# A change to a kernel

A Trainium2 kernel in raw Bass. Each change is traced through the code before it is run; then its result is given, and at the end why.

## The inputs

The reference program's inputs, by name, type and shape:

~~~text
L0_attn_x: float32 [2, 2048, 256]
L0_attn_Wq: float32 [256, 256]
L0_attn_bq: float32 [256]
L0_attn_Wk: float32 [256, 256]
L0_attn_bk: float32 [256]
L0_attn_Wv: float32 [256, 256]
L0_attn_bv: float32 [256]
L0_attn_Wo: float32 [256, 256]
L0_attn_bo: float32 [256]
L0_ffn_w1: float32 [8, 256, 128]
L0_ffn_b1: float32 [8, 128]
L0_ffn_w2: float32 [8, 128, 256]
L0_ffn_b2: float32 [8, 256]
L0_ffn_centroids: float32 [8, 256]
L0_ffn_w_route: float32 [8, 256]
L0_c: float32 [2, 256]
L0_wmod: float32 [256, 1536]
~~~

## The kernel

This version passes the check below. Parts that the changes do not touch are left out, as marked.

~~~python
import math
import concourse.bass as bass
from concourse import mybir
from contextlib import ExitStack
F32 = mybir.dt.float32
F32R = mybir.dt.float32r
ALU = mybir.AluOpType
ACT = mybir.ActivationFunctionType
AXX = mybir.AxisListType.X
P = 128
LN_EPS = 1e-5
DEN_EPS = 1e-6
NORM_EPS2 = 1e-24
GATE_MIN = 0.25
class Unit:
    def __init__(self, it, h, n_units, per_batch):
        self.it, self.h, self.n_units, self.per_batch = it, h, n_units, per_batch
    def plus(self, d):
        k = self.h + d
        return Unit(self.it + k // 2 if k // 2 else self.it, k % 2, self.n_units, self.per_batch)
    def __bool__(self):
        return not isinstance(self.it, int) or 0 <= 2 * self.it + self.h < self.n_units
    def nth(self, i):
        return isinstance(self.it, int) and 2 * self.it + self.h == i
    def count(self, n=1, c=0):
        return self.it * (2 * n) + (self.h * n + c)
    def tile(self, t):
        return self.it * 4 + (2 * self.h + t)
    def batch(self):
        return self.it // (self.per_batch // 2)
def wait(eng, sem, value):
    if isinstance(value, int) and value <= 0:
# ... lines 33 to 39 stand in the diff
    NE, _, HID = w1.shape
    NC = E // P
    NT = S // P
    NU = NT // 2
    UPB = NU // B
    D = 16
    NH = E // D
    assert NC == 2 and HID == P and NE == 8 and B == 2 and UPB % 2 == 0 and NU >= 8
    NP = NE // 2
    ctx = ExitStack()
    with ctx:
        def sb(name, shape, dt=F32):
            return ctx.enter_context(nc.sbuf_tensor(name, shape, dt))
        def sem(name):
            return ctx.enter_context(nc.semaphore(name))
        def unit(u):
            return Unit(u // 2, u % 2, NU, UPB)
        def pipeline(eng, step, start, loop_from, loop_to, stop=NU):
            for u in range(start, loop_from):
                step(unit(u))
            with eng.Fori(loop_from // 2, loop_to // 2) as it:
                for h in range(2):
                    step(Unit(it, h, NU, UPB))
            for u in range(loop_to, stop):
                step(unit(u))
# ... lines 65 to 67 left out
        ones_r = sb("ones_r", [P, P], F32R)
        ones_f = ones_r[:, :].bitcast(F32)
# ... lines 70 to 72 left out
        c_sb = sb("c_sb", [P, NC, B])
        c_exp = sb("c_exp", [P, NC, B])
        c_den = sb("c_den", [P, NC, B])
        c_rec = sb("c_rec", [P, NC, B])
        c_silu = sb("c_silu", [P, NC, B])
        early = sb("early", [P, NC * 6 * E])
        wmod_sb = early[:, :].rearrange("p (c n) -> p c n", c=NC)
# ... lines 80 to 83 left out
        mod_col = sb("mod_col", [P, 4, B])
        mod_row = sb("mod_row", [P, B, 5, E])
# ... lines 86 to 89 left out
        wqkv_hi, wqkv_lo = (setup_r[:, i * n_qkv:(i + 1) * n_qkv].rearrange("p (c n) -> p c n", c=NC) for i in range(2))
        wqkv_raw = q_sb[:, 0:NC * 3, :].rearrange("p (c k) e -> p c (k e)", c=NC)
        m_hi = sb("m_hi", [P, B, NC, E], F32R)
        m_lo = sb("m_lo", [P, B, NC, E], F32R)
# ... lines 94 to 98 left out
        bqk_raw, bo_raw = setup_f[0:33, 0:2 * E], setup_f[0:B, 2 * E:3 * E]
        b2_raw = setup_f[0:NE, 3 * E:4 * E]
        mod_of = setup_f[0:B, 4 * E:8 * E].rearrange("b (k e) -> b k e", k=4)
        ga_bo = hid_g[0:B, 0, 0, :]
        bqk_t = setup_r[0:33, 2 * n_qkv:2 * n_qkv + 2 * E]
        b2_t = setup_r[0:NE, 2 * n_qkv + 2 * E:2 * n_qkv + 3 * E]
        gate_sign, gate_abs, gate_size = (q_sb[0:B, 8 + 2 * k:10 + 2 * k, :] for k in range(3))
        bqk_r = sb("bqk_r", [P, 2 * E], F32R)
        cols_sb = sb("cols_sb", [P, NC * 2 * NE + NC + NE])
        route_raw = cols_sb[:, 0:NC * 2 * NE].rearrange("p (c n) -> p c n", c=NC)
        bv_sb = cols_sb[:, NC * 2 * NE:NC * 2 * NE + NC]
        b1_sb = cols_sb[:, NC * 2 * NE + NC:]
# ... lines 111 to 119 left out
        b2_r = sb("b2_r", [P, E], F32R)
        route_r = sb("route_r", [P, NC, 4 * NE], F32R)
        cent_sq = sb("cent_sq", [P, NC, NE])
# ... lines 123 to 132 left out
        tr_hi = sb("tr_hi", [P, 2, NC, 2 * P], F32R)
        tr_lo = sb("tr_lo", [P, 2, NC, 2 * P], F32R)
# ... lines 135 to 139 left out
        k_sum = sb("k_sum", [P, B, E])
        kv_acc = sb("kv_acc", [P, B, NC, 64])
        ksum_row = sb("ksum_row", [P, B, E])
# ... lines 143 to 155 left out
        bank = [ctx.enter_context(nc.psum_tensor(f"bank{i}", [P, 512], F32)) for i in range(8)]
        chunks = "p (c n) -> p c n"
        mod_dram = nc.dram_tensor("mod_dram", (B, 5, E), F32, kind="Internal").ap()
        g_dram = nc.dram_tensor("g_dram", (2, NE, 2 * P), F32, kind="Internal").ap()
        xn = bank[7][:, :].rearrange("p (t e) -> p t e", t=2)
        lgT = bank[1][0:4 * NE, 0:2 * P]
        lg = bank[1][:, 2 * P:2 * P + 8 * NE].rearrange("p (t k) -> p t k", t=2)
        scratch = bank[1][:, 2 * P + 8 * NE:]
# ... lines 164 to 176 stand in the diff
        cent_done = sem("cent_done"); cent_n2_ready = sem("cent_n2_ready"); cent_ready = sem("cent_ready")
        cent_sq_ready = sem("cent_sq_ready"); route_step = sem("route_step"); route_ready = sem("route_ready")
        b2_split = sem("b2_split"); b2_ready = sem("b2_ready")
        w_hi_done = sem("w_hi_done"); w_ready = sem("w_ready")
        a_bo = sem("a_bo")
        bqk_step = sem("bqk_step"); bqk_ready = sem("bqk_ready")
        a_st = sem("a_st"); a_eps = sem("a_eps"); a_stats = sem("a_stats"); a_pow = sem("a_pow"); a_rstd = sem("a_rstd")
        a_xn = sem("a_xn"); a_tp = sem("a_tp"); a_hf = sem("a_hf"); a_hi = sem("a_hi"); a_lo = sem("a_lo")
        a_qk = sem("a_qk"); a_v = sem("a_v"); a_exp = sem("a_exp"); a_vs = sem("a_vs"); a_neg = sem("a_neg")
        a_fm = sem("a_fm"); a_kst = sem("a_kst"); a_kv = sem("a_kv"); a_acc = sem("a_acc")
        f_ksum = sem("f_ksum"); f_ksrow = sem("f_ksrow"); f_step = sem("f_step"); f_kvm = sem("f_kvm")
        f_m = sem("f_m"); f_m_read = sem("f_m_read"); f_ready = sem("f_ready")
        o_prod = sem("o_prod"); o_den = sem("o_den"); o_z = sem("o_z"); o_qz = sem("o_qz"); o_tp = sem("o_tp")
        o_hi = sem("o_hi"); o_lo = sem("o_lo"); o_y = sem("o_y"); o_x1 = sem("o_x1")
        e_st = sem("e_st"); e_stats = sem("e_stats"); e_eps = sem("e_eps"); e_pow = sem("e_pow")
        e_rstd = sem("e_rstd"); e_xn = sem("e_xn"); e_xc = sem("e_xc")
        e_h = sem("e_h"); e_sq = sem("e_sq"); e_n2 = sem("e_n2"); e_rn = sem("e_rn")
        e_tp = sem("e_tp"); e_hi = sem("e_hi"); e_lo = sem("e_lo")
        e_route = sem("e_route"); e_lgn = sem("e_lgn"); e_gstep = sem("e_gstep"); e_cos = sem("e_cos"); e_logit = sem("e_logit"); e_gnat = sem("e_gnat")
        e_top = sem("e_top"); e_shift = sem("e_shift"); e_gexp = sem("e_gexp"); e_gT = sem("e_gT"); e_gThi = sem("e_gThi"); e_gThi2 = sem("e_gThi2"); e_gTr = sem("e_gTr")
        g_put = sem("g_put"); g_got = [sem(f"g_got{p}") for p in range(NP)]
        e_f1 = sem("e_f1"); e_gelu = sem("e_gelu"); e_mul = sem("e_mul")
        e_hhi = sem("e_hhi"); e_hlo = sem("e_hlo"); e_hlo_v = sem("e_hlo_v")
        e_f2 = sem("e_f2"); e_yg = sem("e_yg"); e_y = sem("e_y")
        last_f2 = sem("last_f2"); last_scaled = sem("last_scaled"); last_y = sem("last_y")
        met_v = sem("met_v"); met_g = sem("met_g"); met_s = sem("met_s")
# ... lines 203 to 206 left out
        def lo_made(u, p):
            if p < 0:
                u, p = u.plus(-1), p + NP
            if u.nth(NU - 1) or u.nth(NU - 2):
                return e_hlo_v, u.count(NP, p + 1) - NP * (NU - 2)
            return e_hlo, u.count(NP, p + 1)
        def sums(u, t):
            return bank[7 * t][:, 0:E] if u.nth(NU - 1) else bank[6][:, t * E:(t + 1) * E]
        def kv_bank(u):
            return bank[2] if u.nth(NU - 1) else bank[6 + u.h]
# ... lines 217 to 221 left out
        def _(sp):
            def load_x(it, h):
                t = it * 4 + 2 * h
                wait(sp, x_in[h], it * 16)
                sp.dma_start(x_sb[:, bass.ds(t, 2), :], x_tiles[:, bass.ds(t, 2), :]).then_inc(x_in[h], 16)
            x_tiles = x.rearrange("(t p) e -> p t e", p=P)
            out_tiles = out.rearrange("(t p) e -> p t e", p=P)
            def load_wmod(k):
                cols_k = slice(k * 2 * E, (k + 1) * 2 * E)
# ... lines 231 to 237 stand in the diff
            load_x(1, 0)
            load_x(1, 1)
            sp.dma_start(w1_raw[:, 0, :, :], w1[:, 0:P, :].rearrange("e p j -> p e j")).then_inc(d_w, 16)
# ... lines 241 to 252 stand in the diff
                wait(sp, e_y, u.count(1, 1))
                sp.dma_start(out_tiles[:, bass.ds(u.tile(0), 2), :],
                             x_sb[:, bass.ds(u.tile(0), 2), :]).then_inc(y_out[u.h], 16)
            def put_gates(u):
                wait(sp, e_gT, u.count(1, 1))
                sp.dma_start(g_dram[u.h, :, :], gT_f[0:NE, u.h, :]).then_inc(g_put, 16)
            def spread_gates(u, p):
                if p == 0:
                    wait(sp, g_put, u.count(16, 16))
                wait(sp, e_mul, u.count(NP, p + 1 - NP))
                sp.dma_start(g_bc[:, p, :, :], g_dram[u.h, 2 * p:2 * p + 2, :].partition_broadcast(P))\
# ... lines 264 to 274 left out
            pipeline(sp, step_e, -1, 2, NU - 2)
            for t in range(2):
                sp.wait_ge(last_y, t + 1)
                sp.dma_start(out_tiles[:, NT - 2 + t, :], x_sb[:, NT - 2 + t, :]).then_inc(y_out[1], 16)
            sp.wait_ge(y_out[0], 16 * (NU // 2))
            sp.wait_ge(y_out[1], 16 * (NU // 2 + 1))
        @block.gpsimd
        def _(pool):
            gp = nc.gpsimd
            gp.memset(ident[:, :], 0.0).then_inc(const_step, 1)
            gp.memset(head_mask[:, :], 1.0).then_inc(const_step, 1)
            gp.memset(minus_half[:, :], -0.5)
            gp.memset(euler[:, :], math.e)
            pool.wait_ge(const_step, 2)
            gp.affine_select(out=ident[:, :], in_=ident[:, :], compare_op=ALU.not_equal, fill=1.0,
                             base=0, pattern=[[-1, P]], channel_multiplier=1).then_inc(const_step, 1)
            heads = head_mask[:, :].rearrange("p (h d) -> p h d", d=D)
            gp.affine_select(out=heads, in_=heads, compare_op=ALU.is_ge, fill=0.0,
                             base=0, pattern=[[-D, P // D], [0, D]], channel_multiplier=1).then_inc(const_step, 1)
            pool.wait_ge(const_step, 4)
            gp.affine_select(out=heads, in_=heads, compare_op=ALU.is_ge, fill=0.0,
                             base=D - 1, pattern=[[D, P // D], [0, D]], channel_multiplier=-1)\
              .then_inc(const_ready, 1)
            gp.memset(k_sum[:, :, :], 0.0).then_inc(a_kst, 1)
            def make_rstd(u, eps, power, done):
                h = u.h
                gp.tensor_scalar(neg_mean[:, h, :], mv[:, h, :, 0], -1.0, None, ALU.mult)
                gp.tensor_scalar(var_eps[:, h, :], mv[:, h, :, 1], LN_EPS, None, ALU.add).then_inc(eps, 1)
                wait(pool, eps, u.count(1, 1))
                gp.tensor_tensor(rstd[:, h, :], var_eps[:, h, :], minus_half[:, 0:2], ALU.pow).then_inc(power, 1)
                wait(pool, power, u.count(1, 1))
                gp.tensor_tensor(neg_mr[:, h, :], neg_mean[:, h, :], rstd[:, h, :], ALU.mult).then_inc(done, 1)
# ... lines 307 to 310 left out
            def split_lo(u):
# ... lines 312 to 314 left out
                gp.tensor_tensor(tr_lo[:, h, :, :], tr_f[:, h, :, :], tr_hi[:, h, :, :].bitcast(F32), ALU.subtract)\
                  .then_inc(a_lo, 1)
            def add_ksum(u):
                b = u.batch()
                for t in range(2):
                    wait(pool, a_fm, u.count(2, t + 1))
                    wait_alone(pool, met_g, a_kst, u.count(2, t + 1))
                    add = gp.tensor_tensor(k_sum[:, b, :], k_sum[:, b, :], k_sb[:, u.h, t, :], ALU.add)
                    add.then_inc(a_kst, 1)
            def add_bo(u):
                wait_alone(pool, met_g, a_xn, u.count(1, 1))
                xt = x_sb[:, bass.ds(u.tile(0), 2), :]
                gp.tensor_tensor(xt, xt, of_batch(mod_row[:, :, 4, :], u.batch()).to_broadcast([P, 2, E]), ALU.add)\
                  .then_inc(a_bo, 1)
            def step_a(u):
                if u.plus(2):
                    rstd_a(u.plus(2))
                if u.plus(1):
                    split_lo(u.plus(1))
                if u.plus(-1):
                    add_ksum(u.plus(-1))
                if u.nth(2):
# ... lines 337 to 356 stand in the diff
                    pool.wait_ge(f_ksrow, 1)
                if u.nth(5):
                    pool.wait_ge(f_ksrow, B)
                wait_alone(pool, met_g, o_z, u.count(1, 0))
                q4 = q_sb[:, bass.ds(u.tile(0), 2), :].rearrange("p t (h d) -> p t h d", d=D)
                ks = of_batch(ksum_row, u.batch()).rearrange("p o (h d) -> p o h d", d=D).to_broadcast([P, 2, NH, D])
                gp.tensor_tensor(prod[:, :, 0:D].rearrange("p (t h) d -> p t h d", t=2), q4, ks, ALU.mult)\
                  .then_inc(o_prod, 1)
            def make_qz(u):
# ... lines 366 to 370 left out
                gp.tensor_tensor(n4, q4, z4, ALU.mult).then_inc(o_qz, 1)
            def rstd_e(u):
                wait(pool, e_stats, u.count(1, 1))
                if u.nth(0):
# ... lines 375 to 377 left out
            def norm_e(u):
                wait(pool, e_lgn, u.count(1, -1))
                wait_alone(pool, met_g, e_sq, u.count(2, 2))
                gp.tensor_scalar(h_n2[:, u.h, :], h_n2[:, u.h, :], NORM_EPS2, None, ALU.max).then_inc(e_n2, 1)
                wait(pool, e_n2, u.count(1, 1))
                gp.tensor_tensor(h_rn[:, u.h, :], h_n2[:, u.h, :], minus_half[:, 0:2], ALU.pow)\
                  .then_inc(e_rn, 1)
            def lo_e(u, p):
                if u.nth(NU - 1) or u.nth(NU - 2):
# ... lines 387 to 389 left out
                gp.tensor_tensor(hid_lo[:, p, :, :], hid_g[:, p % 2, :, :], hid_hi[:, p, :, :].bitcast(F32),
                                 ALU.subtract).then_inc(e_hlo, 1)
            def exp_gates(u):
                wait(pool, e_top, u.count(1, 1))
                gp.tensor_tensor(second_by[:, :], top[:, :, 1], top[:, :, 0], ALU.subtract).then_inc(e_shift, 1)
                wait(pool, e_shift, u.count(1, 1))
                gp.tensor_tensor(g_second[:, :], euler[:, :], second_by[:, :], ALU.pow).then_inc(e_gexp, 1)
            def add_experts(u):
                wait_alone(pool, met_g, e_yg, u.count(1, 1))
                xt = x_sb[:, bass.ds(u.tile(0), 2), :]
                gp.tensor_tensor(xt, xt, y_g[:, :, :], ALU.add).then_inc(e_y, 1)
            def lo_gates(u):
                if not u.plus(-1) or u.nth(NU - 1):
# ... lines 403 to 408 left out
                gp.tensor_tensor(gT_r[32:32 + NE, u.h, :], gT_f[0:NE, u.h, :], gT_r[0:NE, u.h, :].bitcast(F32),
                                 ALU.subtract).then_inc(e_gTr, 1)
            def step_e(u):
# ... lines 412 to 434 left out
                if u.nth(-1):
                    for j in (3, 2, 1):
                        add_bo(unit(NU - j))
            def normalise_centroids():
                pool.wait_ge(cent_n2_ready, 1)
                gp.tensor_tensor(cent_rn[:, :], cent_n2[:, :], minus_half[:, :], ALU.pow).then_inc(cent_ready, 1)
            step_a(u0)
            step_a(unit(1))
            step_a(unit(2))
            normalise_centroids()
            pipeline(gp, step_a, 3, 4, NU - 4, NU - 2)
            pool.wait_ge(f_ksrow, 1)
            gp.memset(prod[:, :, D:D + 1], DEN_EPS)
            make_prod(u0)
            step_a(unit(NU - 2))
            make_qz(u0)
            make_prod(unit(1))
            make_qz(unit(1))
            step_a(unit(NU - 1))
            rstd_e(u0)
# ... lines 455 to 457 left out
            make_prod(unit(3))
            add_bo(unit(NU - 4))
            norm_e(u0)
            rstd_e(unit(1))
            pipeline(gp, step_e, -1, 2, NU - 6)
        @block.scalar
# ... lines 464 to 473 stand in the diff
            def normalise(u):
                wait(act, a_rstd, u.count(1, 1))
                wait(act, a_tp, u.count(1, -1))
                for t in range(2):
                    last = ac.activation(nat[:, u.h, t, :], x_sb[:, u.tile(t), :], ACT.Identity,
                                         bias=neg_mr[:, u.h, t:t + 1], scale=rstd[:, u.h, t:t + 1])
                last.then_inc(a_xn, 1)
            def modulate(u, b):
# ... lines 482 to 484 left out
                for c in range(NC):
                    last = ac.activation(tr_f[:, u.h, c, :], tp[:, c, :], ACT.Identity,
                                         bias=of_batch(mod_col[:, c, :], b), scale=of_batch(mod_col[:, 2 + c, :], b))
                last.then_inc(a_hf, 1)
            def negative_part(u, t):
                wait(act, a_qk, u.count(2, t + 1))
                ac.activation(e_sb[:, t, :], bank[2 + t][:, :], ACT.Relu, scale=-1.0).then_inc(a_neg, 1)
            def exp_qk(u, t):
                wait(act, a_neg, u.count(2, t + 1))
                ac.activation(e_sb[:, t, :], e_sb[:, t, :], ACT.Exp, scale=-1.0).then_inc(a_exp, 1)
            def keep_v(u):
                wait(act, a_v, u.count(1, 1))
                wait(act, a_kv, u.count(1, -1))
                ac.activation(v_sb[:, u.h, :, :].rearrange("p t e -> p (t e)"), bank[4 + u.h][:, :], ACT.Copy)\
                  .then_inc(a_vs, 1)
            def step_a(u):
                negative_part(u, 0)
                if u.plus(1):
                    modulate(u.plus(1), u.plus(1).batch())
                exp_qk(u, 0)
                negative_part(u, 1)
                exp_qk(u, 1)
                if u.plus(2):
                    normalise(u.plus(2))
                if not u.nth(NU - 1):
# ... lines 510 to 518 stand in the diff
            def hi_o(u):
                wait(act, o_tp, u.count(1, 1))
                wait(act, o_y, u.count(1, 0))
                ac.activation(qz_hi[:, :, :].rearrange("p c n -> p (c n)"), bank[0][:, :], ACT.Copy).then_inc(o_hi, 1)
            def normalise_e(u):
                wait(act, e_rstd, u.count(1, 1))
                if u.nth(0):
                    act.wait_ge(a_acc, NU - 1)
                wait(act, e_h, u.count(1, 0))
                for t in range(2):
                    last = ac.activation(xn[:, t, :], x_sb[:, u.tile(t), :], ACT.Identity,
                                         bias=neg_mr[:, u.h, t:t + 1], scale=rstd[:, u.h, t:t + 1])
                last.then_inc(e_xn, 1)
            def square(u):
                wait(act, e_h, u.count(1, 1))
                wait(act, e_rn, u.count(1, -1))
                for t in range(2):
                    wait(act, e_sq, u.count(2, t))
                    ac.activation(sq[:, :], nat[:, u.h, t, :], ACT.Square,
                                  accum_out=h_n2[:, u.h, t:t + 1]).then_inc(e_sq, 1)
            def hi_e(u):
                wait(act, e_tp, u.count(1, 1))
                wait(act, e_f1, u.count(NP, -NP))
                ac.activation(tr_hi[:, u.h, :, :].rearrange("p c n -> p (c n)"), bank[0][:, :], ACT.Copy)\
                  .then_inc(e_hi, 1)
            def keep_gates(u):
                wait(act, e_gT, u.count(1, 1))
                wait(act, e_f2, u.count(NP, 1 - 2 * NP))
                ac.activation(gT_r[0:NE, u.h, :], gT_f[0:NE, u.h, :], ACT.Copy).then_inc(e_gThi, 1)
                ac.activation(gT_r[64:64 + NE, u.h, :], gT_f[0:NE, u.h, :], ACT.Copy).then_inc(e_gThi2, 1)
            def gelu(u, p):
                wait(act, e_f1, u.count(NP, p + 1))
                for j in range(2):
                    e = 2 * p + j
                    half = bank[2 + p][:, 2 * P * j:2 * P * (j + 1)]
                    last = ac.activation(half, half, ACT.Gelu, bias=b1_sb[:, e:e + 1])
                last.then_inc(e_gelu, 1)
            def hi_hid(u, p):
                wait(act, e_mul, u.count(NP, p + 1))
                wait(act, e_f2, u.count(NP, p + 1 - NP))
                ac.activation(hid_hi[:, p, :, :].rearrange("p j n -> p (j n)"),
                              hid_g[:, p % 2, :, :].rearrange("p j n -> p (j n)"), ACT.Copy).then_inc(e_hhi, 1)
# ... lines 561 to 584 left out
            pipeline(ac, step_a, 0, 2, NU - 4, NU - 1)
            hi_o(u0)
            step_a(unit(NU - 1))
            hi_o(unit(1))
            keep_v(unit(NU - 1))
            normalise_e(u0)
            square(u0)
            hi_e(u0)
            pipeline(ac, step_e, -1, 2, NU - 4)
        @block.tensor
        def _(pe):
            te = nc.tensor
            def mm3(out_ap, l_hi, l_lo, r_hi, r_lo, start, stop, shared=False):
                te.matmul(out_ap, l_hi, r_hi, start=start, stop=False, skip_group_check=shared)
                te.matmul(out_ap, l_hi, r_lo, start=False, stop=False, skip_group_check=shared)
                return te.matmul(out_ap, l_lo, r_hi, start=False, stop=stop, skip_group_check=shared)
            def transposes(of, to):
                dst = to[:, :].rearrange(chunks, c=NC)
                for c in range(NC):
                    for t in range(2):
                        last = te.transpose(dst[:, c, t * P:(t + 1) * P], of[:, t, c * P:(c + 1) * P],
                                            ident[:, :])
                return last
            def tp_a(u):
                wait(pe, a_xn, u.count(1, 1))
                wait(pe, a_hf, u.count(1, -1))
                if u.nth(NU - 2):
                    pe.wait_ge(f_ksrow, 1)
                if u.nth(NU - 1):
                    pe.wait_ge(f_m_read, 1)
                transposes(nat[:, u.h, :, :], bank[u.h]).then_inc(a_tp, 1)
            def qk(u, t):
                h = u.h
                if t == 0:
# ... lines 619 to 633 stand in the diff
                    for c in range(NC):
                        last = mm3(bank[4 + h][:, t * E:(t + 1) * E], tr_hi[:, h, c, tok], tr_lo[:, h, c, tok],
                                   wqkv_hi[:, c, 2 * E:3 * E], wqkv_lo[:, c, 2 * E:3 * E], c == 0, c == NC - 1)
                last.then_inc(a_v, 1)
            def kv(u):
                h = u.h
# ... lines 640 to 647 stand in the diff
                            f = slice(c * P + half, c * P + half + 64)
                            last = te.matmul(kv_bank(u)[half:half + 64, c * 64:(c + 1) * 64], v_sb[:, h, t, f],
                                             k_sb[:, h, t, f], start=(t == 0), stop=(t == 1))
# ... lines 651 to 663 stand in the diff
                for c in range(NC):
                    last = te.matmul(bank[5][:, k * B:(k + 1) * B], wmod_sb[:, c, k * P:(k + 1) * P],
                                     c_silu[:, c, :], start=(c == 0), stop=(c == NC - 1))
            last.then_inc(modcol_done, 1)
            pe.wait_ge(const_ready, 1)
# ... lines 669 to 689 stand in the diff
            def make_m(b, to):
                pe.wait_ge(f_kvm, b + 1)
                for c in range(NC):
                    last = te.matmul(to[:, c * E:(c + 1) * E], kv_m[:, c, :], wo_sb[:, c, :], start=True, stop=True)
                last.then_inc(f_m, 1)
            pe.wait_ge(a_hf, NU - 3)
            sum_k(0, bank[0][:, 0:E])
            step_a(unit(NU - 3))
            pe.wait_ge(d_wo, 16)
# ... lines 699 to 705 left out
            def attend(u):
                b = u.batch()
                wait(pe, o_lo, u.count(1, 1))
                for t in range(2):
                    tok = slice(t * P, (t + 1) * P)
                    to = bank[0][:, t * E:(t + 1) * E]
                    for c in range(NC):
                        last = mm3(to, qz_hi[:, c, tok], qz_lo[:, c, tok], m_hi[:, b, c, :], m_lo[:, b, c, :],
# ... lines 714 to 720 left out
            def route(u):
# ... lines 722 to 724 left out
                for c in range(NC):
                    for k, part in enumerate((tr_hi, tr_lo)):
                        last = te.matmul(lgT, route_r[:, c, :], part[:, h, c, :],
                                         start=(c == 0 and k == 0), stop=(c == NC - 1 and k == 1))
                last.then_inc(e_route, 1)
            def first(u, p):
                h = u.h
                wait(pe, e_mul, u.count(NP, p + 1 - NP))
                if u.nth(0) and p == 0:
                    pe.wait_ge(a_acc, NU + 1)
                if u.nth(0) and p == 2:
                    pe.wait_ge(f_m_read, B)
                for j in range(2):
                    e = 2 * p + j
                    to = bank[2 + p][:, 2 * P * j:2 * P * (j + 1)]
                    for c in range(NC):
                        last = mm3(to, w1_hi[:, c, e, :], w1_lo[:, c, e, :], tr_hi[:, h, c, :], tr_lo[:, h, c, :],
                                   c == 0, c == NC - 1)
                last.then_inc(e_f1, 1)
            def second(u, p):
                wait(pe, *lo_made(u, p))
                if u.nth(0) and p == 0:
                    pe.wait_ge(f_ready, B)
                    pe.wait_ge(b2_ready, 1)
                if p == 0:
                    wait(pe, e_gTr, u.count(1, 1))
                    wait(pe, e_gThi2, u.count(1, 1))
                    if not u.nth(NU - 1):
                        wait(pe, e_yg, u.count(1, 0))
                for t in range(2):
                    tok = slice(t * P, (t + 1) * P)
                    to = sums(u, t)
                    if p == 0:
                        te.matmul(to, gT_r[:, u.h, tok], b2_r[:, :], start=(t == 0 or u.nth(NU - 1)), stop=False, skip_group_check=True)
                    for j in range(2):
                        e = 2 * p + j
                        last = mm3(to, hid_hi[:, p, j, tok], hid_lo[:, p, j, tok], w2_hi[:, e, :],
                                   w2_lo[:, e, :], False, p == NP - 1 and j == 1, True)
                last.then_inc(e_f2, 1)
            def second_at_end():
                p = NP - 1
                pe.wait_ge(e_hhi, NU * NP)
                for t in range(2):
                    for j in range(2):
                        for w2_part in (w2_hi, w2_lo):
                            te.matmul(sums(unit(NU - 1), t), hid_hi[:, p, j, t * P:(t + 1) * P],
                                      w2_part[:, 2 * p + j, :], start=False, stop=False, skip_group_check=True)
                wait(pe, *lo_made(unit(NU - 1), p))
                for t in range(2):
                    for j in range(2):
                        last = te.matmul(sums(unit(NU - 1), t), hid_lo[:, p, j, t * P:(t + 1) * P],
                                         w2_hi[:, 2 * p + j, :], start=False, stop=(j == 1), skip_group_check=True)
                    last.then_inc(last_f2, 1)
            def step_e(u):
                if u and not u.nth(0):
# ... lines 780 to 782 left out
                if u and not u.nth(0):
                    first(u, 1)
                if u.nth(-1):
# ... lines 786 to 790 left out
                if u.nth(-1):
# ... lines 792 to 806 left out
            step_a(unit(NU - 2))
            qk(unit(NU - 1), 0)
            tp_o(u0)
            qk(unit(NU - 1), 1)
            pe.wait_ge(f_ready, 1)
            attend(u0)
# ... lines 813 to 818 left out
            tp_e(u0)
            pe.wait_ge(w_ready, NU)
            pe.wait_ge(route_ready, 1)
            route(u0)
            pipeline(te, step_e, -1, 2, NU - 4)
# ... lines 824 to 826 left out
        def _(dve):
            ve = nc.vector
            TT = ve.tensor_tensor
            for rows in (bqk_r[:, :], b2_r[:, :], gT_r[:, :, :], g_nat[:, :, :]):
                last = ve.memset(rows.bitcast(F32), 0.0)
            last.then_inc(zero_rows, 1)
            ve.memset(ones_r[:, :].bitcast(F32), 1.0).then_inc(ones_ready, 1)
# ... lines 834 to 845 left out
            def stats_a(u):
                stats_of(u, lambda: dve.wait_ge(x_in[u.h], (u.it + 1) * 16), a_st, a_stats, a_rstd)
            u0 = unit(0)
            stats_a(u0)
            dve.wait_ge(c_exp_ready, 1)
            ve.tensor_scalar(c_den[:, :, :], c_exp[:, :, :], 1.0, None, ALU.add).then_inc(silu_step, 1)
            dve.wait_ge(silu_step, 1)
# ... lines 853 to 859 stand in the diff
            ve.tensor_scalar(mod_col[:, 2:4, :], mc[:, 2:4, :], 1.0, None, ALU.add).then_inc(modcol_ready, 1)
            def split_a(u):
                h = u.h
# ... lines 863 to 868 stand in the diff
            last.then_inc(qkv_ready, 1)
# ... lines 870 to 875 stand in the diff
                ve.tensor_copy(b2_r[0:NE, :], b2_raw)
                ve.tensor_copy(b2_r[32:32 + NE, :], b2_raw)
                ve.tensor_copy(b2_t, b2_raw).then_inc(b2_split, 1)
                dve.wait_ge(b2_split, 1)
                TT(b2_r[64:64 + NE, :], b2_raw, b2_t.bitcast(F32), ALU.subtract).then_inc(b2_ready, 1)
            def clip_centroids():
                dve.wait_ge(cent_done, 1)
                ve.tensor_scalar(cent_n2[:, :], bank[5][:, 0:NE], NORM_EPS2, None, ALU.max).then_inc(cent_n2_ready, 1)
            def split_route():
                n = 2 * NE
                dve.wait_ge(cent_ready, 1)
                TT(route_raw[:, :, 0:NE], route_raw[:, :, 0:NE],
                   cent_rn[:, :].rearrange("p (o e) -> p o e", o=1).to_broadcast([P, NC, NE]), ALU.mult)\
                    .then_inc(route_step, 1)
                dve.wait_ge(route_step, 1)
                ve.tensor_copy(route_r[:, :, 0:n], route_raw).then_inc(route_step, 1)
# ... lines 892 to 917 stand in the diff
                wait(dve, a_exp, u.count(2, t + 1))
                if t == 0:
                    wait(dve, a_kv, u.count(1, -1))
                    wait(dve, a_kst, u.count(2, -1))
                ve.scalar_tensor_tensor(q_sb[:, u.tile(t), :], bank[2 + t][:, 0:E], 1.0, e_sb[:, t, 0:E],
                                        ALU.add, ALU.max)
                ve.scalar_tensor_tensor(k_sb[:, h, t, :], bank[2 + t][:, E:2 * E], 1.0, e_sb[:, t, E:2 * E],
                                        ALU.add, ALU.max).then_inc(a_fm, 1)
            def add_kv(u):
# ... lines 927 to 930 left out
                TT(acc, acc, kv_bank(u)[:, 0:P], ALU.add).then_inc(a_acc, 1)
            def split_weights(u):
                i = u.count(1, 0)
                if isinstance(i, int):
                    dve.wait_ge(d_w, 48)
                src = w_raw[:, bass.ds(i, 1), :]
                hi = w_hi[:, bass.ds(i, 1), :]
                ve.tensor_copy(hi, src).then_inc(w_hi_done, 1)
                wait(dve, w_hi_done, u.count(1, 1))
                TT(w_lo[:, bass.ds(i, 1), :], src, hi.bitcast(F32), ALU.subtract).then_inc(w_ready, 1)
            def step_a(u):
                if u.plus(-2):
                    add_kv(u.plus(-2))
                if not u.nth(0) and not u.nth(1):
                    split_weights(u)
                if u.plus(1):
                    split_a(u.plus(1))
                feature_map(u, 0)
                feature_map(u, 1)
                if u.nth(0) or u.nth(1):
                    split_weights(u)
                if u.nth(3):
                    split_b2()
                    split_route()
                if u.plus(3):
# ... lines 956 to 964 stand in the diff
                dve.wait_ge(f_ksrow, b + 1)
                dve.wait_ge(a_acc, UPB * (b + 1) + 1)
                wait(dve, f_m, b)
                for c in range(NC):
                    for half in HALVES:
                        rows = slice(half, half + 64)
                        last = ve.scalar_tensor_tensor(kv_b[rows, c, :],
                                                       ksum_row[rows, b, c * P + half:c * P + half + 64],
                                                       bv_sb[rows, c:c + 1], kv_acc[rows, b, c, :], ALU.mult, ALU.add)
                last.then_inc(f_step, 1)
                dve.wait_ge(f_step, 2 * b + 1)
                for half in HALVES:
                    rows = slice(half, half + 64)
                    mask = head_mask[rows, half:half + 64].rearrange("p (o n) -> p o n", o=1).to_broadcast([64, NC, 64])
                    last = TT(kv_m[rows, :, half:half + 64], kv_b[rows, :, :], mask, ALU.mult)
                last.then_inc(f_kvm, 1)
            def split_m(b, product):
                dve.wait_ge(f_m, b + 1)
                for c in range(NC):
                    last = TT(m_f[:, c, :], product[:, c * E:(c + 1) * E], mod_row[:, b, 0, :], ALU.mult)
# ... lines 985 to 990 left out
            def denominators(u):
                wait(dve, o_prod, u.count(1, 1))
                wait(dve, o_qz, u.count(1, 0))
                ve.tensor_reduce(den[:, :, :].rearrange("p t h -> p (t h)"), prod, axis=AXX, op=ALU.add).then_inc(o_den, 1)
# ... lines 995 to 1000 left out
            def add_attention(u):
                wait(dve, o_y, u.count(1, 1))
                if u.nth(0):
                    dve.wait_ge(a_bo, NU - 4)
                if u.nth(NU - 4):
                    dve.wait_ge(a_bo, NU)
                xt = x_sb[:, bass.ds(u.tile(0), 2), :]
                TT(xt, xt, bank[0][:, :].rearrange("p (t e) -> p t e", t=2), ALU.add).then_inc(o_x1, 1)
            def stats_e(u):
                def x_ready():
                    if u.nth(0):
# ... lines 1012 to 1014 left out
            def modulate_e(u):
                h, b = u.h, u.batch()
                if u.nth(0):
# ... lines 1018 to 1020 left out
                shift_b, cb = (of_batch(mod_row[:, :, k, :], b).to_broadcast([P, 2, E]) for k in (1, 2))
                TT(xn, xn, cb, ALU.mult).then_inc(e_xc, 1)
# ... lines 1023 to 1025 left out
                TT(nat[:, h, :, :], xn, shift_b, ALU.add).then_inc(e_h, 1)
            def lo_e(u):
                h = u.h
                wait(dve, e_hi, u.count(1, 1))
                TT(tr_lo[:, h, :, :].rearrange("p c n -> p (c n)"), bank[0][:, :],
                   tr_hi[:, h, :, :].rearrange("p c n -> p (c n)").bitcast(F32), ALU.subtract).then_inc(e_lo, 1)
            def gate(u, p):
# ... lines 1033 to 1036 left out
                TT(hid_g[:, s, :, :].rearrange("p j n -> p (j n)"), bank[2 + p][:, :],
                   g_bc[:, p, :, :].rearrange("p j n -> p (j n)"), ALU.mult).then_inc(e_mul, 1)
# ... lines 1039 to 1044 left out
            def gates_a(u):
# ... lines 1046 to 1053 left out
                TT(cos, cos, h_rn[:, u.h, :].rearrange("p (t k e) -> p t k e", k=1, e=1).to_broadcast([P, 2, 2, NE]),
                   ALU.mult).then_inc(e_cos, 1)
                wait(dve, e_cos, u.count(1, 1))
                ve.tensor_reduce(logit, lg.rearrange("p t (k e) -> p t e k", e=NE), axis=AXX, op=ALU.add)\
# ... lines 1058 to 1063 left out
                TT(first_of[:, :, :], logit, top[:, :, 0:1].to_broadcast([P, 2, NE]), ALU.is_ge)
                TT(second_of, logit, top[:, :, 1:2].to_broadcast([P, 2, NE]), ALU.is_ge).then_inc(e_gstep, 1)
            def gates_b(u):
                wait(dve, e_gstep, u.count(G, 1))
                wait(dve, e_gexp, u.count(1, 1))
                for t in range(2):
                    last = ve.scalar_tensor_tensor(g_sel[:, t, :], second_of[:, t, :], g_second[:, t:t + 1],
                                                   first_of[:, t, :], ALU.mult, ALU.max)
                last.then_inc(e_gstep, 1)
                wait(dve, e_gstep, u.count(G, 2))
                ve.tensor_reduce(g_sum[:, :], g_sel, axis=AXX, op=ALU.add).then_inc(e_gstep, 1)
# ... lines 1075 to 1078 left out
                TT(g_nat[:, :, 0:NE], g_sel, rec, ALU.mult).then_inc(e_gnat, 1)
# ... lines 1080 to 1087 left out
            def scale_experts(u):
# ... lines 1089 to 1091 left out
                TT(y_g, bank[6][:, :].rearrange("p (t e) -> p t e", t=2),
                   of_batch(mod_row[:, :, 3, :], b).to_broadcast([P, 2, E]), ALU.mult).then_inc(e_yg, 1)
# ... lines 1094 to 1162 left out
            for t in range(2):
                dve.wait_ge(last_f2, t + 1)
                TT(y_g[:, t, :], sums(unit(NU - 1), t), mod_row[:, B - 1, 3, :], ALU.mult).then_inc(last_scaled, 1)
                dve.wait_ge(last_scaled, t + 1)
                xt = x_sb[:, NT - 2 + t, :]
                TT(xt, xt, y_g[:, t, :], ALU.add).then_inc(last_y, 1)
def kernel(**inputs):
# ... lines 1170 to 1173 left out
    B, S, E = a["attn_x"].shape
# ... lines 1175 to 1197 left out
~~~

## The check

Each version is built for the chip and then run in the instruction-level simulator with its race detector on. The run must end, and the outputs must be finite and agree with the reference within bounds. A version can fail by a data race, a semaphore race, a deadlock, NaN or inf, wrong values, a read of memory that it has not written, or a refusal by the build. The simulator fills memory that was never written with NaN and refuses most reads of bytes that still belong to an earlier tile. The race detector takes semaphore waits and drains, with what follows from them, as order. Queue order serves between TensorE's matmuls and transposes, except in the row-tile case below; on another engine it does not order a compute instruction's write after an earlier compute instruction's read, whatever the distance. It also counts as data races, when nothing orders them, two engines on one PSUM bank and 32-partition quadrant, reads included; two matmuls from different row tiles of one tiling mode into one bank and quadrant; and two Pool instructions in which different Q7 cores both read or both write the same 16 partitions, the cores being counted from each operand's start partition. A wait on an engine's compute instruction covers its earlier compute instructions. Most reads of SBUF or PSUM bytes last written under another tensor's name are refused, padding included.

## Change 1, to the kernel above

~~~diff
--- before.py
+++ after.py
@@ -33,7 +33,8 @@
         return
     eng.wait_ge(sem, value)
 HALVES = (0, 64)
-N_SMALL = 5
+WARM = 14
+N_SMALL = 3
 def adaln_block(nc, x, wqkvT, rows, cols, woT, w1, w2, b2, cT, wmod, out):
     S, E = x.shape
     B = cT.shape[1]
@@ -164,13 +165,13 @@
         logit, second_of, g_sel = (
             scratch[:, 2 * i * NE:2 * (i + 1) * NE].rearrange("p (t e) -> p t e", t=2) for i in range(3))
         d_c = sem("d_c"); d_wmod = [sem(f"d_wmod{k}") for k in range(3)]; d_qkv = sem("d_qkv")
-        d_wo = sem("d_wo"); d_w = sem("d_w"); d_small = sem("d_small")
+        d_wo = sem("d_wo"); d_w = sem("d_w"); d_small = sem("d_small"); d_bias = sem("d_bias")
         x_in = [sem(f"x_in{h}") for h in range(2)]
         y_out = [sem(f"y_out{h}") for h in range(2)]
         const_step = sem("const_step"); const_ready = sem("const_ready")
         c_exp_ready = sem("c_exp_ready"); silu_step = sem("silu_step"); silu_ready = sem("silu_ready")
         modcol_done = sem("modcol_done"); modcol_ready = sem("modcol_ready")
-        modrow_done = sem("modrow_done"); modrow_step = sem("modrow_step"); modrow_ready = sem("modrow_ready")
+        modrow_done = sem("modrow_done"); modrow_step = sem("modrow_step"); modrow_read = sem("modrow_read"); modrow_ready = sem("modrow_ready")
         mod_put = sem("mod_put"); mod_got = sem("mod_got")
         qkv_step = sem("qkv_step"); qkv_ready = sem("qkv_ready")
         zero_rows = sem("zero_rows"); ones_ready = sem("ones_ready")
@@ -231,7 +232,8 @@
                 sp.dma_start(wmod_sb[:, :, cols_k], wmod_chunks[:, :, cols_k]).then_inc(d_wmod[k], 16)
             load_x(0, 0)
             load_wmod(0)
-            sp.dma_start(wqkv_raw[:, :, :], wqkvT.rearrange("(c p) n -> p c n", p=P)).then_inc(d_qkv, 16)
+            for c in range(NC):
+                sp.dma_start(wqkv_raw[:, c, :], wqkvT[c * P:(c + 1) * P, :]).then_inc(d_qkv, 16)
             load_x(0, 1)
             load_wmod(1)
             load_wmod(2)
@@ -241,12 +243,15 @@
             sp.dma_start(w1_raw[:, 1, :, :], w1[:, P:2 * P, :].rearrange("e p j -> p e j")).then_inc(d_w, 16)
             sp.dma_start(w2_raw, w2.rearrange("e p d -> p e d")).then_inc(d_w, 16)
             sp.dma_start(wo_sb[:, :, :], woT.rearrange("(c p) n -> p c n", p=P)).then_inc(d_wo, 16)
+            for it in range(2, 4):
+                load_x(it, 0)
+                load_x(it, 1)
             sp.wait_ge(modrow_ready, 1)
             sp.dma_start(mod_dram[:, 0:4, :], mod_of).then_inc(mod_put, 16)
             sp.dma_start(mod_dram[:, 4, :], ga_bo).then_inc(mod_put, 16)
             sp.wait_ge(mod_put, 32)
             sp.dma_start(mod_row[:, :, :, :], mod_dram.partition_broadcast(P)).then_inc(mod_got, 16)
-            with sp.Fori(2, NU // 2) as it:
+            with sp.Fori(4, NU // 2) as it:
                 for h in range(2):
                     load_x(it, h)
             def store(u):
@@ -337,20 +342,15 @@
                     pool.wait_ge(mod_got, 16)
                 if u.plus(-2) and not u.plus(-2).nth(NU - 4) and not u.plus(-2).nth(NU - 3):
                     add_bo(u.plus(-2))
-            def split_bqk():
-                pool.wait_ge(d_small, 16 * N_SMALL)
-                pool.wait_ge(zero_rows, 1)
+            def low_bqk():
                 pool.wait_ge(a_rstd, 1)
-                gp.tensor_copy(bqk_t[32:33, :], bqk_raw[32:33, :]).then_inc(bqk_step, 1)
-                pool.wait_ge(bqk_step, 1)
-                gp.tensor_copy(bqk_r[0:1, :], bqk_raw[0:1, :]).then_inc(bqk_step, 1)
                 pool.wait_ge(bqk_step, 2)
                 gp.tensor_tensor(bqk_r[32:33, :], bqk_raw[32:33, :], bqk_t[32:33, :].bitcast(F32), ALU.subtract)\
                   .then_inc(bqk_ready, 1)
                 pool.wait_ge(bqk_ready, 1)
             u0 = unit(0)
             rstd_a(u0)
-            split_bqk()
+            low_bqk()
             rstd_a(u0.plus(1))
             def make_prod(u):
                 if u.nth(0):
@@ -464,10 +464,11 @@
         def _(act):
             ac = nc.scalar
             act.dma_start(c_sb[:, :, :], cT.rearrange("(c p) b -> p c b", p=P)).then_inc(d_c, 16)
+            act.dma_start(bqk_raw[0:1, :], rows[:, 0:2 * E]).then_inc(d_bias, 16)
+            act.dma_start(bqk_raw[32:33, :], rows[:, 0:2 * E]).then_inc(d_bias, 16)
             act.wait_ge(d_c, 16)
             ac.activation(c_exp[:, :, :], c_sb[:, :, :], ACT.Exp, scale=-1.0).then_inc(c_exp_ready, 1)
-            small = [(bqk_raw[0:1, :], rows[:, 0:2 * E]), (bqk_raw[32:33, :], rows[:, 0:2 * E]),
-                     (bo_raw, rows[0, 2 * E:3 * E].partition_broadcast(B)), (cols_sb[:, :], cols), (b2_raw, b2[0:NE, :])]
+            small = [(bo_raw, rows[0, 2 * E:3 * E].partition_broadcast(B)), (cols_sb[:, :], cols), (b2_raw, b2[0:NE, :])]
             assert len(small) == N_SMALL
             for to, of in small:
                 act.dma_start(to, of).then_inc(d_small, 16)
@@ -510,9 +511,10 @@
                     keep_v(u)
             u0 = unit(0)
             normalise(u0)
-            act.wait_ge(d_qkv, 16)
-            for c in range(NC):
-                ac.activation(wqkv_hi[:, c, :], wqkv_raw[:, c, :], ACT.Copy).then_inc(qkv_step, 1)
+            act.wait_ge(zero_rows, 1)
+            act.wait_ge(d_bias, 32)
+            ac.activation(bqk_t[32:33, :], bqk_raw[32:33, :], ACT.Copy).then_inc(bqk_step, 1)
+            ac.activation(bqk_r[0:1, :], bqk_raw[0:1, :], ACT.Copy).then_inc(bqk_step, 1)
             act.wait_ge(modcol_ready, 1)
             modulate(u0, 0)
             normalise(u0.plus(1))
@@ -619,15 +621,17 @@
                     wait(pe, a_lo, u.count(1, 1))
                 tok = slice(t * P, (t + 1) * P)
                 wait(pe, a_fm, u.count(2, t - 1))
-                te.matmul(bank[2 + t][:, :], ones_r[:, :], bqk_r[:, :], start=True, stop=False)
                 for c in range(NC):
-                    last = mm3(bank[2 + t][:, :], tr_hi[:, h, c, tok], tr_lo[:, h, c, tok],
-                               wqkv_hi[:, c, 0:2 * E], wqkv_lo[:, c, 0:2 * E], False, c == NC - 1)
-                last.then_inc(a_qk, 1)
+                    mm3(bank[2 + t][:, :], tr_hi[:, h, c, tok], tr_lo[:, h, c, tok],
+                        wqkv_hi[:, c, 0:2 * E], wqkv_lo[:, c, 0:2 * E], c == 0, False)
+                if u.nth(0) and t == 0:
+                    pe.wait_ge(ones_ready, 1)
+                    pe.wait_ge(bqk_ready, 1)
+                te.matmul(bank[2 + t][:, :], ones_r[:, :], bqk_r[:, :], start=False, stop=True).then_inc(a_qk, 1)
             def v(u):
                 h = u.h
                 wait(pe, a_vs, u.count(1, -1))
-                if u.nth(1):
+                if u.nth(3):
                     pe.wait_ge(cent_n2_ready, 1)
                 for t in range(2):
                     tok = slice(t * P, (t + 1) * P)
@@ -640,8 +644,8 @@
                 wait(pe, a_fm, u.count(2, 2))
                 wait(pe, a_vs, u.count(1, 1))
                 wait(pe, a_acc, u.count(1, 0))
-                if u.nth(0):
-                    pe.wait_ge(modrow_ready, 1)
+                if u.nth(1):
+                    pe.wait_ge(modrow_read, 2)
                 for c in range(NC):
                     for t in range(2):
                         for half in HALVES:
@@ -651,13 +655,18 @@
                 last.then_inc(a_kv, 1)
             def step_a(u):
                 qk(u, 0)
-                if u.plus(1):
+                if u.plus(1) and not u.nth(0):
                     tp_a(u.plus(1))
                 qk(u, 1)
+                if u.nth(0):
+                    tp_a(u.plus(1))
                 v(u)
                 if u.plus(-1):
                     kv(u.plus(-1))
             u0 = unit(0)
+            pe.wait_ge(zero_rows, 1)
+            for _ in range(WARM):
+                te.matmul(bank[3][:, 0:E], b2_r[:, 0:P], b2_r[:, :], start=True, stop=True)
             pe.wait_ge(d_wmod[0], 16)
             pe.wait_ge(silu_ready, 1)
             for k in range(4):
@@ -669,21 +678,21 @@
             tp_a(u0)
             def mod_rows(k):
                 pe.wait_ge(d_wmod[1 + k], 16)
+                wait(pe, modrow_read, k)
                 for c in range(NC):
-                    last = te.matmul(bank[6 + k][0:B, :], c_silu[:, c, :], wmod_sb[:, c, 2 * E * (k + 1):2 * E * (k + 2)],
+                    last = te.matmul(bank[7][0:B, :], c_silu[:, c, :], wmod_sb[:, c, 2 * E * (k + 1):2 * E * (k + 2)],
                                      start=(c == 0), stop=(c == NC - 1))
                 last.then_inc(modrow_done, 1)
+            pe.wait_ge(qkv_ready, 1)
+            step_a(u0)
             mod_rows(0)
-            pe.wait_ge(ones_ready, 1)
-            pe.wait_ge(qkv_ready, 1)
-            pe.wait_ge(bqk_ready, 1)
-            step_a(u0)
+            step_a(unit(1))
             mod_rows(1)
             pe.wait_ge(cent_sq_ready, 1)
             for c in range(NC):
                 last = te.matmul(bank[5][:, 0:NE], ones_f, cent_sq[:, c, :], start=(c == 0), stop=(c == NC - 1))
             last.then_inc(cent_done, 1)
-            pipeline(te, step_a, 1, 2, NU - 4, NU - 3)
+            pipeline(te, step_a, 2, 2, NU - 4, NU - 3)
             def sum_k(b, to):
                 pe.wait_ge(a_kst, 2 * UPB * (b + 1) + 1)
                 te.matmul(to, ones_f, k_sum[:, b, :], start=True, stop=True).then_inc(f_ksum, 1)
@@ -853,7 +862,8 @@
             ve.reciprocal(c_rec[:, :, :], c_den[:, :, :]).then_inc(silu_step, 1)
             dve.wait_ge(silu_step, 2)
             TT(c_silu[:, :, :], c_sb[:, :, :], c_rec[:, :, :], ALU.mult).then_inc(silu_ready, 1)
-            stats_a(u0.plus(1))
+            dve.wait_ge(d_qkv, 16)
+            ve.tensor_copy(wqkv_hi[:, 0, :], wqkv_raw[:, 0, :]).then_inc(qkv_step, 1)
             dve.wait_ge(modcol_done, 1)
             mc = bank[5][:, 0:4 * B].rearrange("p (k b) -> p k b", b=B)
             ve.tensor_copy(mod_col[:, 0:2, :], mc[:, 0:2, :])
@@ -863,6 +873,8 @@
                 wait(dve, a_hf, u.count(1, 1))
                 wait(dve, a_v, u.count(1, -1))
                 ve.tensor_copy(tr_hi[:, h, :, :], tr_f[:, h, :, :]).then_inc(a_hi, 1)
+            dve.wait_ge(d_qkv, 32)
+            ve.tensor_copy(wqkv_hi[:, 1, :], wqkv_raw[:, 1, :]).then_inc(qkv_step, 1)
             for c in range(NC):
                 dve.wait_ge(qkv_step, c + 1)
                 last = TT(wqkv_lo[:, c, :], wqkv_raw[:, c, :], wqkv_hi[:, c, :].bitcast(F32), ALU.subtract)
@@ -870,6 +882,7 @@
             split_a(u0)
             dve.wait_ge(a_hi, 1)
             TT(tr_lo[:, 0, :, :], tr_f[:, 0, :, :], tr_hi[:, 0, :, :].bitcast(F32), ALU.subtract).then_inc(a_lo, 1)
+            stats_a(u0.plus(1))
             dve.wait_ge(d_small, 16 * N_SMALL)
             TT(cent_sq[:, :, :], route_raw[:, :, 0:NE], route_raw[:, :, 0:NE], ALU.mult).then_inc(cent_sq_ready, 1)
             def split_b2():
@@ -892,26 +905,22 @@
                 dve.wait_ge(route_step, 2)
                 TT(route_r[:, :, n:2 * n], route_raw, route_r[:, :, 0:n].bitcast(F32), ALU.subtract)\
                     .then_inc(route_ready, 1)
-            def mod_rows():
-                dve.wait_ge(modrow_done, 2)
-                ga, shift_b = (bank[6][0:B, k * E:(k + 1) * E] for k in range(2))
-                cb, gb = (bank[7][0:B, k * E:(k + 1) * E] for k in range(2))
-                ve.tensor_copy(mod_of[:, 1, :], shift_b)
-                ve.tensor_scalar(mod_of[:, 2, :], cb, 1.0, None, ALU.add)
-                both = ((0, ga), (1, gb))
-                for i, src in both:
-                    last = ve.tensor_scalar(gate_sign[:, i, :], src, 0.0, 2.0, ALU.is_ge, ALU.mult)
-                last.then_inc(modrow_step, 1)
-                dve.wait_ge(modrow_step, 1)
-                for i, src in both:
-                    last = ve.scalar_tensor_tensor(gate_abs[:, i, :], gate_sign[:, i, :], -1.0, src, ALU.add, ALU.mult)
-                last.then_inc(modrow_step, 1)
-                dve.wait_ge(modrow_step, 2)
-                ve.tensor_scalar(gate_size, gate_abs, GATE_MIN, None, ALU.max).then_inc(modrow_step, 1)
-                dve.wait_ge(modrow_step, 3)
-                ve.scalar_tensor_tensor(mod_of[:, 0:4:3, :], gate_sign, -1.0, gate_size, ALU.add, ALU.mult)\
-                  .then_inc(modrow_step, 1)
-                dve.wait_ge(modrow_step, 4)
+            def mod_rows(k):
+                dve.wait_ge(modrow_done, k + 1)
+                sources = [bank[7][0:B, i * E:(i + 1) * E] for i in range(2)]
+                gate, other = sources[k], sources[1 - k]
+                ve.tensor_scalar(mod_of[:, 1 + k, :], other, float(k), None, ALU.add)
+                ve.tensor_scalar(gate_sign[:, k, :], gate, 0.0, 2.0, ALU.is_ge, ALU.mult).then_inc(modrow_step, 1)
+                dve.wait_ge(modrow_step, 3 * k + 1)
+                ve.scalar_tensor_tensor(gate_abs[:, k, :], gate_sign[:, k, :], -1.0, gate, ALU.add, ALU.mult)\
+                  .then_inc(modrow_read, 1)
+                dve.wait_ge(modrow_read, k + 1)
+                ve.tensor_scalar(gate_size[:, k, :], gate_abs[:, k, :], GATE_MIN, None, ALU.max).then_inc(modrow_step, 1)
+                dve.wait_ge(modrow_step, 3 * k + 2)
+                ve.scalar_tensor_tensor(mod_of[:, 3 * k, :], gate_sign[:, k, :], -1.0, gate_size[:, k, :],
+                                        ALU.add, ALU.mult).then_inc(modrow_step, 1)
+            def bias_o():
+                dve.wait_ge(modrow_step, 6)
                 TT(ga_bo, bo_raw, mod_of[:, 0, :], ALU.mult).then_inc(modrow_ready, 1)
             def feature_map(u, t):
                 h = u.h
@@ -956,9 +965,12 @@
                     stats_a(u.plus(3))
             stats_a(unit(2))
             step_a(u0)
-            mod_rows()
+            mod_rows(0)
+            step_a(unit(1))
+            mod_rows(1)
+            bias_o()
             clip_centroids()
-            pipeline(ve, step_a, 1, 4, NU - 4, NU - 3)
+            pipeline(ve, step_a, 2, 4, NU - 4, NU - 3)
             def mask_kv(b, sums):
                 dve.wait_ge(f_ksum, b + 1)
                 ve.tensor_copy(ksum_row[:, b, :], sums).then_inc(f_ksrow, 1)
~~~

### Trace

1. The hunks, in the diff's order.
- Constants: WARM = 14 is new, N_SMALL goes from 5 to 3.
- Semaphores: d_bias and modrow_read are new.
- SP: wqkv_raw is loaded by two DMAs, one per c, both on d_qkv. load_x for it = 2, 3 moves ahead of the modrow_ready wait, and Fori starts at 4.
- Pool: split_bqk becomes low_bqk, which loses two copies and the waits on d_small and zero_rows.
- ACT: it issues the bias DMAs on d_bias. The wqkv_hi copies go, and the bqk_t and bqk_r copies come, on bqk_step.
- PE qk: the bias matmul moves to the end of the group. v's wait moves from nth(1) to nth(3).
- PE kv: the wait becomes modrow_read 2 at nth(1). tp_a(1) moves behind qk(0,1).
- PE: warm-up matmuls write bank 3. mod_rows(k) uses bank 7 for both k. The centroid matmul now follows step_a(1), and the pipeline starts at 2.
- DVE: wqkv_hi copies, stats_a(1) later, mod_rows split in two, bias_o, pipeline from 2.

2. N_SMALL: `small` now holds three DMAs, and `d_small` waits are for 48, the full total. d_bias has two DMAs and its only wait is 32, also full. Neither lets a partial count pass.

3. load_x: `wait(sp, x_in[h], it * 16)` precedes each load, so for it = 2 the earlier 32 increments of x_in[0] have arrived before the third DMA is issued. DVE's wait for `(u.it + 1) * 16` therefore names one DMA. Tiles 8 to 15 of x_sb are only filled earlier, and it = 4 onward follows in the loop.

4. d_qkv: SP issues, with no wait between them,
`sp.dma_start(wqkv_raw[:, c, :], ...).then_inc(d_qkv, 16)` for c = 0 and 1. DVE then runs
`dve.wait_ge(d_qkv, 16)`
`ve.tensor_copy(wqkv_hi[:, 0, :], wqkv_raw[:, 0, :])`.
Can 16 be reached without chunk 0 having landed? The total is 32, with both DMAs in flight together. The Trainium skill's DMA page says that the 16 engines finish independently, each adding its share, and that when two DMAs in flight share one semaphore the later DMA's early completions can fill the count of the earlier. Ten increments from c = 0 and six from c = 1 meet the wait while part of chunk 0 is missing. The queue being SP for both does not help, since completion is not FIFO per issuing engine. No other wait on d_qkv precedes it, and the previous `act.wait_ge(d_qkv, 16)`, for a single DMA, is gone. So this wait can be met by different increments. The later `dve.wait_ge(d_qkv, 32)` is full, but comes after the copy of chunk 0. This is a semaphore race, and the copy also loses its order against the DMA's write.

5. Bias path: ACT waits zero_rows and d_bias 32 and writes bqk_t[32:33] and bqk_r[0:1]; its two increments of bqk_step make Pool's wait for 2 mean both. Pool writes bqk_r[32:33] and signals bqk_ready. At unit 0 PE waits ones_ready and bqk_ready before the bias matmul. The zero_rows wait dropped on Pool is implied through ACT. The group opens with c == 0 and closes with stop=True, so accumulation still sees every term.

6. Could moving stats_a(1) deadlock? DVE reaches it after split_a(0), which needs a_hf 1: ACT modulate(0), needing modcol_ready, a_tp 1 and a finished bqk copy. None of these needs unit 1. ACT then waits in normalise(1) for a_rstd 2, supplied after stats_a(1). PE qk(0,0) and qk(0,1) need a_lo 1 and bqk_ready, and tp_a(1) comes after them. ACT modulate(1) needs tp_a(1), and PE qk(0,1) waits a_fm 0, so it does not need ACT. The printed lines show no cycle.

7. Warm-up: b2_r was zeroed under zero_rows, which PE waits for. Bank 3 is next written by PE in qk(0,1) with c == 0 starting the group, so TensorE order serves.

8. The centroid matmul writes bank 5 columns 0 to 7 after step_a(1). v(1) has just written `bank[4 + h]` = bank 5, and ACT's keep_v(1) reads all 512 columns after a_v 2. Does PE wait for a_vs 2 before the centroid matmul? v(1) waits a_vs 0, mod_rows(1) waits d_wmod[2] and modrow_read 1, and the matmul waits cent_sq_ready. modrow_read 1 comes from DVE after its step_a(0), which says nothing of keep_v(1). Nothing printed orders them: a data race on bank 5 and, in the same 32-partition quadrants, a bank conflict.

9. kv(1): the guard `if u.nth(1): pe.wait_ge(modrow_read, 2)` would have to fire inside step_a(2). `pipeline(te, step_a, 2, 2, ...)` has an empty unrolled part, so unit 2 is already in Fori with a register it. `nth` returns False unless `it` is an int, so the wait is not emitted. kv(1) writes bank 7 while DVE's mod_rows(1) may still read it. a_acc 1 would cover it only if add_kv(0) gives the first increment; the waits for `NU + 1` elsewhere suggest an extra initial increment, whose line is left out. The fault stays probable.

10. v(3) likewise loses cent_n2_ready, being in the loop. Here qk(3,0) waits a_fm 5, from feature_map(2,0), which DVE runs after clip_centroids; a wait on an engine's compute instruction covers its earlier compute instructions, so bank 5's reader is ordered.

11. DVE mod_rows: for k = 0, gate is columns 0 to E and other the rest, with scalar 0.0 giving shift. For k = 1, gate is the second half and other gets 1.0. modrow_step waits 1, 2, 4, 5, 6 match two increments per call only if the second call begins at 2: it increments to 3, while `3 * k + 1` = 4 is awaited. The count after call 0 is 2, so call 1 raises it to 3 and then waits for 4. Its next increment on modrow_step is behind that wait, and the intervening increment goes to modrow_read. No other printed line increments modrow_step.

12. Step 11 therefore shows a certain hang: DVE stops in mod_rows(1) at `dve.wait_ge(modrow_step, 3 * k + 1)` with value 3. bias_o's wait for 6 could never be met either, since only four increments exist. Everything behind DVE stops, SP at modrow_ready included.

13. Ranking: the d_qkv race is met much earlier, at DVE's first weight copy, and does not depend on a schedule for the detector, since both increments are unordered at the wait. The hang is certain but comes after step_a(1), as does the bank 5 race. If the detector accepted the two DMAs as ordered, the hang or bank 5 race would follow. The forecast is a semaphore race on d_qkv first.

Verdict before the run: it fails with a semaphore race (chance of passing: 2 in 100).

### Result

The version failed with a semaphore race.

~~~text
SemaphoreRace: DVE (I-3499) waits for semaphore $104 d_qkv >= 16, which can be met by SP (I-54) (incremented it to 16) and also by SP (I-55) (incremented it to 32): on hardware the wait may pass after either.
~~~

## Trying a fix

Step 4 names this race: DVE I-3499 waits for d_qkv ($104) >= 16, while SP I-54 and I-55 bring it to 16 and 32. Each chunk needs its own semaphore. Steps 8 and 9 hold too, so `a_vs` 2 and the lost `modrow_read` guard are supplied.

~~~diff
--- before.py
+++ after.py
@@ -165,5 +165,5 @@
         logit, second_of, g_sel = (
             scratch[:, 2 * i * NE:2 * (i + 1) * NE].rearrange("p (t e) -> p t e", t=2) for i in range(3))
-        d_c = sem("d_c"); d_wmod = [sem(f"d_wmod{k}") for k in range(3)]; d_qkv = sem("d_qkv")
+        d_c = sem("d_c"); d_wmod = [sem(f"d_wmod{k}") for k in range(3)]; d_qkv = [sem(f"d_qkv{c}") for c in range(NC)]
         d_wo = sem("d_wo"); d_w = sem("d_w"); d_small = sem("d_small"); d_bias = sem("d_bias")
         x_in = [sem(f"x_in{h}") for h in range(2)]
@@ -234,5 +234,5 @@
             load_wmod(0)
             for c in range(NC):
-                sp.dma_start(wqkv_raw[:, c, :], wqkvT[c * P:(c + 1) * P, :]).then_inc(d_qkv, 16)
+                sp.dma_start(wqkv_raw[:, c, :], wqkvT[c * P:(c + 1) * P, :]).then_inc(d_qkv[c], 16)
             load_x(0, 1)
             load_wmod(1)
@@ -690,8 +690,9 @@
             mod_rows(1)
             pe.wait_ge(cent_sq_ready, 1)
+            pe.wait_ge(a_vs, 2)
             for c in range(NC):
                 last = te.matmul(bank[5][:, 0:NE], ones_f, cent_sq[:, c, :], start=(c == 0), stop=(c == NC - 1))
             last.then_inc(cent_done, 1)
-            pipeline(te, step_a, 2, 2, NU - 4, NU - 3)
+            pipeline(te, step_a, 2, 4, NU - 4, NU - 3)
             def sum_k(b, to):
                 pe.wait_ge(a_kst, 2 * UPB * (b + 1) + 1)
@@ -863,5 +864,5 @@
             dve.wait_ge(silu_step, 2)
             TT(c_silu[:, :, :], c_sb[:, :, :], c_rec[:, :, :], ALU.mult).then_inc(silu_ready, 1)
-            dve.wait_ge(d_qkv, 16)
+            dve.wait_ge(d_qkv[0], 16)
             ve.tensor_copy(wqkv_hi[:, 0, :], wqkv_raw[:, 0, :]).then_inc(qkv_step, 1)
             dve.wait_ge(modcol_done, 1)
@@ -874,5 +875,5 @@
                 wait(dve, a_v, u.count(1, -1))
                 ve.tensor_copy(tr_hi[:, h, :, :], tr_f[:, h, :, :]).then_inc(a_hi, 1)
-            dve.wait_ge(d_qkv, 32)
+            dve.wait_ge(d_qkv[1], 16)
             ve.tensor_copy(wqkv_hi[:, 1, :], wqkv_raw[:, 1, :]).then_inc(qkv_step, 1)
             for c in range(NC):
~~~

Each d_qkv wait now counts one DMA in full. `a_vs` 2 puts keep_v(1) before the centroid matmul, and unrolling units 2 and 3 emits both PE guards without a visible cycle. Step 11 miscounts: mod_rows increments `modrow_step` three times per call, so waits 4, 5 and 6 can be met. One semaphore is added. The remaining risk is an alias or wait in the left-out lines. Chance of passing: 85 in 100.

The patched version passed the check.

The run confirms that the patched version passes, though not on a chip. One `d_qkv` semaphore per chunk cures the reported race, and both chunks still load separately. The chunks do not strictly need one each: on one semaphore, a wait for the full 32 before the first copy would also name both DMAs, but chunk 0 could then not be copied before chunk 1 has landed. `pe.wait_ge(a_vs, 2)` and the unrolled units 2 and 3 went in with it, so no run tested either alone. The first gives up any overlap of the centroid matmul with `keep_v` of unit 1. The printed lines show no other place to mend.

## Why change 1 failed

An intermediate count on a semaphore that two DMAs in flight share does not show which of them has landed. The Trainium skill's DMA page gives the ground: the engines finish independently, and the later DMA's early completions can fill the wait.

Before the change one DMA loaded both chunks, so the ACT wait had a single source.

The fault is real on a chip: the page reports stale reads of this kind on trn2, so `wqkv_hi` could be copied from bytes not yet landed.

The trace in hindsight. Step 4 decided it, and its mixed-increment arithmetic is sound.

Step 11 is false where it counts "two increments per call". Each call makes three: the `gate_sign` line, the `gate_size` line and the last multiply. Call 1 starts from 3, so its waits for 4 and 5 and the 6 of `bias_o` are met. Step 12's "certain hang" and "only four increments exist" fall: there are six. Step 13's "The hang is certain" falls too. The patched version keeps all these waits and ends.

Step 8's bank 5 race stands on the printed lines, though no run showed it; the patched version closes it with `pe.wait_ge(a_vs, 2)`. Step 9's missing wait is real; the initial `a_acc` increment it leans on is in left-out lines. The patched version unrolls units 2 and 3, so the wait is emitted. The first result settles only the `d_qkv` doubt.

To carry over. When one DMA is split into several that keep its semaphore, check each wait below the new total: with the DMAs in flight together, a partial count does not show which of them has landed.
